# Two-slot gather buffer for the expert phase: index lists and row gathers run two experts ahead

A Trainium2 kernel in raw Bass, reviewed for correctness before it was run.

## The reference

~~~python
import numpy as np
import jax
import jax.numpy as jnp
def _softmax(x, axis=-1):
    return jax.nn.softmax(x, axis=axis)
def _gelu(x):
    return jax.nn.gelu(x, approximate=True)
def _silu(x):
    return jax.nn.silu(x)
def _sigmoid(x):
    return jax.nn.sigmoid(x)
def _layernorm(x, axis=-1, eps=1e-05):
    m = jnp.mean(x, axis=axis, keepdims=True)
    v = jnp.var(x, axis=axis, keepdims=True)
    return (x - m) / jnp.sqrt(v + eps)
def _scatter_add(tgt, idx, src, axis=0):
    return tgt.at[idx].add(src)
def _segment_sum(src, seg, n):
    return jax.ops.segment_sum(src, seg, n)
kernel_name = 'mk_seq_postln_d1_jaxref_r4_0fdc2e'
def setup_inputs(seed: int=0):
    np.random.seed(seed)
    _w = jnp.asarray
    def _L0_attn_setup():
        import jax, jax.numpy as jnp
        import numpy as np
        LN_EPS = 1e-05
        def _phi(x):
            return jax.nn.elu(x) + 1.0
        key = jax.random.key(seed)
        ks = jax.random.split(key, 5)
        B, N, D = (4, 2048, 256)
        s = 1.0 / np.sqrt(D)
        return {'H': jax.random.normal(ks[0], (B, N, D), dtype=jnp.float32), 'W_qkv': jax.random.normal(ks[1], (3 * D, D), dtype=jnp.float32) * s, 'b_qkv': jax.random.normal(ks[2], (3 * D,), dtype=jnp.float32) * 0.01, 'W_proj': jax.random.normal(ks[3], (D, D), dtype=jnp.float32) * s, 'b_proj': jax.random.normal(ks[4], (D,), dtype=jnp.float32) * 0.01, 'gamma': jnp.ones((D,), dtype=jnp.float32), 'beta': jnp.zeros((D,), dtype=jnp.float32)}
    _L0_attn_in = _L0_attn_setup()
    def _L0_ffn_setup():
        import jax, jax.numpy as jnp
        import numpy as np
        B, S, H = (4, 512, 256)
        E = 8
        GS = 2
        NG = E // GS
        F = int(H * 4 * (2.0 / 3.0))
        key = jax.random.key(seed)
        ks = jax.random.split(key, 7)
        sc_h = 1.0 / np.sqrt(H)
        sc_f = 1.0 / np.sqrt(F)
        return {'x': jax.random.normal(ks[0], (B, S, H), dtype=jnp.float32), 'Wr': jax.random.normal(ks[1], (H, E), dtype=jnp.float32) * sc_h, 'br': jnp.zeros((E,), dtype=jnp.float32), 'W_up': jax.random.normal(ks[2], (NG, H, F), dtype=jnp.float32) * sc_h, 'b_up': jax.random.normal(ks[3], (NG, F), dtype=jnp.float32) * 0.01, 'W_down': jax.random.normal(ks[4], (E, F, H), dtype=jnp.float32) * sc_f, 'b_down': jax.random.normal(ks[5], (E, H), dtype=jnp.float32) * 0.01}
    _L0_ffn_in = _L0_ffn_setup()
    _d = {'L0_attn_H': _L0_attn_in['H'], 'L0_attn_W_qkv': _L0_attn_in['W_qkv'], 'L0_attn_b_qkv': _L0_attn_in['b_qkv'], 'L0_attn_W_proj': _L0_attn_in['W_proj'], 'L0_attn_b_proj': _L0_attn_in['b_proj'], 'L0_attn_gamma': _L0_attn_in['gamma'], 'L0_attn_beta': _L0_attn_in['beta'], 'L0_ffn_Wr': _L0_ffn_in['Wr'], 'L0_ffn_br': _L0_ffn_in['br'], 'L0_ffn_W_up': _L0_ffn_in['W_up'], 'L0_ffn_b_up': _L0_ffn_in['b_up'], 'L0_ffn_W_down': _L0_ffn_in['W_down'], 'L0_ffn_b_down': _L0_ffn_in['b_down']}
    _x0 = _d['L0_attn_H']
    _d['L0_attn_H'] = jax.random.normal(jax.random.fold_in(jax.random.key(seed), 1), (1, 4096, 256), dtype=_x0.dtype)
    del _x0
    return _d
def reference(L0_attn_H, L0_attn_W_qkv, L0_attn_b_qkv, L0_attn_W_proj, L0_attn_b_proj, L0_attn_gamma, L0_attn_beta, L0_ffn_Wr, L0_ffn_br, L0_ffn_W_up, L0_ffn_b_up, L0_ffn_W_down, L0_ffn_b_down):
    def _L0_attn_ref(H, W_qkv, b_qkv, W_proj, b_proj, gamma, beta):
        import jax, jax.numpy as jnp
        import numpy as np
        LN_EPS = 1e-05
        def _phi(x):
            return jax.nn.elu(x) + 1.0
        B, N, D = H.shape
        num_heads = 16
        head_dim = D // num_heads
        residual = H
        qkv = jnp.einsum('bnd,ed->bne', H, W_qkv) + b_qkv
        qkv = qkv.reshape(B, N, 3, num_heads, head_dim).transpose(2, 0, 3, 1, 4)
        q, k, v = (qkv[0], qkv[1], qkv[2])
        q = _phi(q)
        k = _phi(k)
        kv = jnp.einsum('bhnd,bhnv->bhdv', k, v)
        k1 = k.sum(axis=2)
        qkv_out = jnp.einsum('bhnd,bhdv->bhnv', q, kv)
        qk1 = jnp.sum(q * k1[:, :, None, :], axis=-1, keepdims=True)
        out = qkv_out / jnp.clip(qk1, 1e-06, None)
        out = out.reshape(B, N, D)
        out = jnp.einsum('bnd,ed->bne', out, W_proj) + b_proj
        mu = out.mean(axis=-1, keepdims=True)
        var = out.var(axis=-1, keepdims=True)
        out = (out - mu) * jax.lax.rsqrt(var + LN_EPS) * gamma + beta
        return out + residual
    def _L0_ffn_ref(x, Wr, br, W_up, b_up, W_down, b_down):
        import jax, jax.numpy as jnp
        import numpy as np
        B, S, H = (4, 512, 256)
        E = 8
        GS = 2
        NG = E // GS
        F = int(H * 4 * (2.0 / 3.0))
        b, s, h = x.shape
        n_tok = b * s
        k = n_tok // E
        xf = x.reshape(n_tok, h)
        logits = xf @ Wr + br
        Sm = jax.nn.softmax(logits, axis=-1)
        G_t, idx_t = jax.lax.top_k(Sm.T, k)
        G = G_t.T
        idx = idx_t.T
        tokens = xf[idx]
        group = jnp.arange(E) // GS
        Wu = W_up[group]
        bu = b_up[group]
        mid = jax.nn.silu(jnp.einsum('keh,ehf->kef', tokens, Wu) + bu)
        out = jnp.einsum('kef,efh->keh', mid, W_down) + b_down
        y = jnp.zeros_like(xf).at[idx].add(G[..., None] * out)
        return y.reshape(b, s, h)
    x = L0_attn_H
    x = _layernorm(x + _L0_attn_ref(x, L0_attn_W_qkv, L0_attn_b_qkv, L0_attn_W_proj, L0_attn_b_proj, L0_attn_gamma, L0_attn_beta), axis=-1)
    x = _layernorm(x + _L0_ffn_ref(x, L0_ffn_Wr, L0_ffn_br, L0_ffn_W_up, L0_ffn_b_up, L0_ffn_W_down, L0_ffn_b_down), axis=-1)
    return x
_drawn_inputs = setup_inputs
def setup_inputs(seed=0):
    import zlib
    import numpy as np
    out = dict(_drawn_inputs(seed))
    spreads = {'L0_attn_gamma': (1.0, 0.2), 'L0_attn_beta': (0.0, 0.1), 'L0_ffn_br': (0.0, 0.1)}
    factors = {'L0_ffn_b_up': 25.214, 'L0_ffn_b_down': 8.0}
    for name, (base, spread) in spreads.items():
        noise = np.random.default_rng([zlib.crc32(name.encode()), seed]).standard_normal(out[name].shape)
        drawn = base * np.exp(spread * noise) if base else spread * noise
        out[name] = jnp.asarray(drawn.astype(out[name].dtype))
    for name, factor in factors.items():
        out[name] = (out[name] * factor).astype(out[name].dtype)
    return out
~~~

## The kernel before

This version passed the check below.

Parts that the change does not touch are left out, as marked.

~~~python
from contextlib import ExitStack
import numpy as np
import concourse.bass as bass
from concourse import mybir
P = 128
ALU = mybir.AluOpType
ACT = mybir.ActivationFunctionType
AX = mybir.AxisListType
F32 = mybir.dt.float32
BF16 = mybir.dt.bfloat16
I32 = mybir.dt.int32
N = 4096
D = 256
C = D // P
HEADS = 16
HD = D // HEADS
HH = HEADS // C
TB = 4
BLK = TB * P
NT = N // P
NB = NT // TB
E = 8
GS = 2
G = E // GS
F = int(D * 4 * (2.0 / 3.0))
FT = -(-F // P)
FR = F - (FT - 1) * P
KSEL = N // E
KT = KSEL // P
EPS = 1e-5
ROW = D + E
HC = D + 2
CH = 2 * P
NCH = N // CH
BITS = 30
RB = 2
ROUNDS = BITS // RB
LATE = E - GS
NORMS = NT + GS * KT
CAND = (1 << RB) - 1
HIGH = (BITS - 16) // RB
C_ID, C_HEAD, C_SAME, C_BEFORE, C_IOTA = (P * i for i in range(5))
C_HEAD8 = 5 * P
C_FOUR = C_HEAD8 + HH
C_TILE = C_FOUR + KT
C_PART = C_TILE + NT
C_HALF = C_PART + 1
C_EPS = C_HALF + 2 * TB
C_NEG = C_EPS + 2 * TB
C_PICK = C_NEG + 2 * TB
C_ALL = C_PICK + P
R_BK, R_BP, R_GAMMA, R_BETA = (D * i for i in range(4))
R_BR = 4 * D
R_ALL = R_BR + E
PER = N // 2 // P
PARTS = 3
HALF = PER // TB
def constants():
# ... lines 59 to 74 left out
    return c, np.tile(np.array(steps, np.int32), (P, 1))
def build(nc, x, xt, xtq, wqkv, bq, bv, wp, rows, wr, wup, bup, wdn, cst, steps, out):
    with ExitStack() as ctx:
        def sb(name, shape, dt=F32):
            return ctx.enter_context(nc.sbuf_tensor(name, shape, dt))
        def sem(name):
            return ctx.enter_context(nc.semaphore(name))
        table = nc.dram_tensor("table", [N, ROW], F32, kind="Internal").ap()
        ysum = nc.dram_tensor("ysum", [N, D], F32, kind="Internal").ap()
        ps = ctx.enter_context(nc.psum_tensor("ps", [P, 8, 512], F32))
# ... lines 85 to 127 left out
        sv = sb("sv", [P, CH])
        cand = sb("cand", [P, CAND], I32)
        thr = sb("thr", [P, 1 + CAND])
        cnt = sb("cnt", [P, CAND], BF16)
# ... lines 132 to 146 left out
        need = sb("need", [P, 1])
        slot_i = sb("slot_i", [P, CH], I32)
        part_i = sb("part_i", [P, CH], I32)
        part_f = sb("part_f", [P, E, NT], BF16)
        four_i = sb("four_i", [P, CH], I32)
        four_f = sb("four_f", [P, CH])
        dead = ht_all[:].rearrange("p c n -> p (c n)")
        mid = dead[:, 0:FT * KSEL].rearrange("p (f k) -> p f k", f=FT)
        hot = dead[:, FT * KSEL:FT * KSEL + NT * P // 2].bitcast(BF16).rearrange("p (k s) -> p k s", s=NT)
        spare = sb("spare", [P, 1])
        eq4 = sb("eq4", [P, NT, KT])
        pay = sb("pay", [P, NT, 2, KT], BF16)
        idp = sb("idp", [P, 2 * KT])
        idx = sb("idx", [P, 2, KT], I32)
        idx_add = sb("idx_add", [P, KT], I32)
        gate = sb("gate", [P, 2, KT])
        wup_s = sb("wup_s", [P, C, F])
        wdn_s = sb("wdn_s", [P, FT, D])
        xg = sb("xg", [P, KT, ROW])
        xgt = sb("xgt", [P, C, KSEL])
        yb = sb("yb", [P, KT, D])
        y_late = early[:, 0:KT * D].rearrange("p (j d) -> p j d", j=KT)
        y_last = early[:, 6 * KT * D:7 * KT * D].rearrange("p (j d) -> p j d", j=KT)
        o_late = early[:, KT * D:3 * KT * D].rearrange("p (k j d) -> p k j d", k=GS, j=KT)
        stats = early[:, 3 * KT * D:4 * KT * D]
        iotas = early[:, 4 * KT * D:4 * KT * D + P * NT // 2].bitcast(BF16).rearrange("p (k s) -> p k s", s=NT)
        fst = stats[:, 0:TB * 6].rearrange("p (t s) -> p t s", t=TB)
        fmv = stats[:, 32:32 + 2 * NORMS].rearrange("p (t s) -> p t s", s=2)
        fve, frs, fmr, fnm = (stats[:, at:at + NORMS] for at in range(32 + 2 * NORMS, 32 + 6 * NORMS, NORMS))
        s_stood = sem("s_stood")
        s_keyw = sem("s_keyw")
# ... lines 178 to 233 left out
        s_pick = sem("s_pick")
        s_pickmm = sem("s_pickmm")
        s_slot = sem("s_slot")
        s_spare = sem("s_spare")
        s_iotas = sem("s_iotas")
        s_wup = sem("s_wup")
        s_wdn = sem("s_wdn")
        s_eq4 = sem("s_eq4")
        s_hot = sem("s_hot")
        s_idmm = sem("s_idmm")
        s_idp = sem("s_idp")
        s_idx = sem("s_idx")
        s_gat = sem("s_gat")
        s_first = [sem(f"s_first{j}") for j in range(KT)]
        s_gate = sem("s_gate")
        s_xtmm = sem("s_xtmm")
        s_xt = sem("s_xt")
        s_umm = sem("s_umm")
        s_mid = sem("s_mid")
        s_midone = sem("s_midone")
        s_dmm = sem("s_dmm")
        s_y = sem("s_y")
        s_idadd = sem("s_idadd")
        s_ybfree = sem("s_ybfree")
        s_add = sem("s_add")
        s_yin = [sem(f"s_yin{i}") for i in range(NB)]
# ... lines 260 to 270 left out
        s_late = sem("s_late")
        ident = cs[:, C_ID:C_ID + P]
        table_t = table.rearrange("(s p) c -> p s c", p=P)
        ysum_t = ysum.rearrange("(s p) c -> p s c", p=P)
        out_t = out.rearrange("(s p) c -> p s c", p=P)
        x_t = x.rearrange("(s p) c -> p s c", p=P)
# ... lines 277 to 279 left out
        def pair_steps(eng, step):
            for j in range(4):
                step(0, j, "first")
            with eng.Fori(1, NB // 2 - 1) as i:
                for j in range(4):
                    step(i, j, "loop")
            for j in range(4):
                step(NB // 2 - 1, j, "last")
            for j in range(2):
                step(NB // 2, j, "drain")
        def tile_steps(eng, step):
            for kind, begin, end in (("attend", 0, HALF), ("begin", HALF, HALF + 1),
                                     ("second", HALF + 1, HALF + 2), ("both", HALF + 2, NB - 1),
                                     ("attended", NB - 1, NB), ("again", NB, NB + 1), ("rows", NB + 1, NB + HALF - 1),
                                     ("last", NB + HALF - 1, NB + HALF), ("drain", NB + HALF, NB + HALF + 1),
                                     ("end", NB + HALF + 1, NB + HALF + 2)):
                if end - begin == 1:
# ... lines 297 to 315 left out
        def _(sp):
            sp.dma_start(wqkv_s[:, :, D:2 * D], wqkv.rearrange("(c p) e -> p c e", p=P)[:, :, D:2 * D]).then_inc(s_keyw, 16)
            def load_block(i, half):
                b = 2 * i + half
                cols = bass.ds(b * BLK, BLK)
                sp.dma_start(ht_ring[:, half], xt_t[:, :, cols]).then_inc(s_ring[half], 16)
                sp.dma_start(h_all[:, bass.ds(b * TB, TB), 0:D], x_t[:, bass.ds(b * TB, TB), :]).then_inc(s_h[half], 16)
            sp.dma_start(ht_ring[:, 0], xt_t[:, :, 0:BLK]).then_inc(s_ring[0], 16)
            sp.dma_start(rw[:], rows).then_inc(s_rows, 16)
# ... lines 325 to 348 left out
            def load_up(g):
                sp.dma_start(wup_s[:], wup[bass.ds(g, 1)].rearrange("g (c p) f -> p (g c) f", p=P)).then_inc(s_wup, 16)
            def load_down(e):
                full = (FT - 1) * P
                sp.dma_start(wdn_s[:, 0:FT - 1, :],
                             wdn[bass.ds(e, 1), 0:full, :].rearrange("g (f p) d -> p (g f) d", p=P)).then_inc(s_wdn, 16)
                sp.dma_start(wdn_s[0:FR + 1, FT - 1:FT, :],
                             wdn[bass.ds(e, 1), full:F + 1, :].rearrange("g p d -> p g d")).then_inc(s_wdn, 16)
            load_up(0)
            load_down(0)
            def store(m, u):
                stand(sp, s_x1, TB * m + (u + 1 + TB))
                tile = TB * m + u
                sp.dma_start(table_t[:, bass.ds(tile, 1), 0:D], x1[:, u:u + 1, :]).then_inc(s_x1out[u], 16)
                sp.dma_start(ysum_t[:, bass.ds(tile, 1), :], x1[:, u:u + 1, :]).then_inc(s_x1out[u], 16)
            def regroup(row, t):
                sp.dma_start(att[:, t % TB:t % TB + 1, :], heads[:, bass.ds(row, 1), :]).then_inc(s_attin[t % TB], 16)
            def move(n, t, kind):
                row = TB * (n - HALF) + t
                if has_row(kind, t, 4):
                    store(n - HALF - 1, t)
                if has_row(kind, t, 0) and not (kind in ("begin", "again") if t == 0 else kind in ("attended", "last")):
                    if t == 1 and kind in ("begin", "again"):
                        sp.wait_ge(s_att, (PER if kind == "begin" else NT) + 2)
                    stand(sp, s_turnmm, row)
                    regroup(row + 3, t + 3)
            for t in range(TB):
                sp.sem_inc(s_x1out[t], 32)
            tile_steps(sp, move)
            sp.wait_ge(s_prob, 1)
            with nc.allow_non_contiguous_dma(reason="eight probabilities a token"):
                sp.dma_start(table_t[:, :, D:ROW], prob[:]).then_inc(s_probout, 16)
            for e in range(1, GS):
                sp.wait_ge(s_dmm, KT * e)
                load_down(e)
            with sp.Fori(1, G - 1) as g:
                stand(sp, s_umm, GS * FT * g)
                load_up(g)
                for k in range(GS):
                    stand(sp, s_dmm, GS * KT * g + KT * k)
                    load_down(GS * g + k)
            sp.wait_ge(s_umm, FT * LATE)
            load_up(G - 1)
            sp.wait_ge(s_dmm, KT * LATE)
            load_down(LATE)
            sp.wait_ge(s_ybfree, LATE + 1)
            sp.wait_ge(s_gat, 16 * KT * (E - 1))
            sp.wait_ge(s_ylate, 16 * KT)
            for b in range(NB):
                tiles = slice(b * TB, (b + 1) * TB)
                sp.dma_start(h_all[:, tiles, 0:D], ysum_t[:, tiles, :]).then_inc(s_yin[b], 16)
            def store_block(b):
                tiles = slice(b * TB, (b + 1) * TB)
                sp.dma_start(out_t[:, tiles, :], h_all[:, tiles, 0:D]).then_inc(s_out, 16)
            for b in range(2):
                sp.wait_ge(s_fin, TB * (b + 1))
                store_block(b)
            sp.wait_ge(s_dmm, KT * (E - 1))
            load_down(E - 1)
# ... lines 408 to 413 left out
            for b in range(NB - 2, NB):
                sp.wait_ge(s_fin_last, TB * (b - NB + 3))
                store_block(b)
            sp.wait_ge(s_late, 16 * GS * KT)
        @block.tensor
        def _(pe):
            def keys(i, j, kind):
# ... lines 421 to 431 left out
                if has(kind, j, 2):
                    back = j - 2
                    pe.wait_ge(s_key, 4 * i + (back + 1))
                    if j % 2 == 0:
                        if j == 0:
                            pe.wait_ge(s_h[1], 16 * i)
                        else:
                            pe.wait_ge(s_h[0], 16 * i + 16)
                    for u in range(2):
                        for c in range(C):
                            begins = kind == "first" and back == 0 and u == 0
                            ends_ = kind == "drain" and j == 1 and u == 1
                            mm = pe.matmul(ps[:, 2 + c, 0:HC], key[:, back % 4, u, c * P:(c + 1) * P],
# ... lines 445 to 475 left out
            def turn_tiles(n, t, kind):
# ... lines 477 to 480 left out
                if has_row(kind, t, 0):
                    if kind in ("begin", "again"):
                        pe.wait_ge(s_att, (PER if kind == "begin" else NT) + 2)
                        source = heads[:, row, :]
                    else:
                        pe.wait_ge(s_attin[t], 16 * (n - HALF) - (16 if kind in ("rows", "last") else 0))
                        source = att[:, t, :]
                    for c in range(C):
# ... lines 489 to 497 left out
            def tokens(n, t, kind):
                row = TB * (n - HALF) + t
                if attends(kind):
# ... lines 501 to 506 left out
                    mm.then_inc(s_amm, 1)
                if not (kind == "begin" and t == 0):
                    turn_tiles(n, t, kind)
                if has_row(kind, t, 6):
                    pe.wait_ge(s_turned, row + 1)
                    for c in range(C):
                        mm = pe.matmul(ps[:, 7, bass.ds((row - 6) * E, E)], turned[:, (t - 1) % TB, C + c, :], wr_s[:, c, :],
                                       start=(c == 0), stop=(c == C - 1))
                    mm.then_inc(s_lmm, 1)
                if has_row(kind, t, 1):
                    pe.wait_ge(s_turned, row + 1)
                    pe.wait_ge(s_zg, row)
                    bank = ps[:, 5 + (t - 1) % 2, 0:D]
                    pe.matmul(bank, pick_parts[:], bp_parts[:], start=True, stop=False)
                    for c in range(C):
                        mm = pe.matmul(bank, turned[:, (t - 1) % TB, c, :], wp_s[:, c, :], start=False, stop=(c == C - 1))
                    mm.then_inc(s_zmm, 1)
                if prefetches(kind) and t < C:
# ... lines 525 to 534 left out
            for h in range(2):
                mm = pe.transpose(ps[:, 0, h * P:(h + 1) * P], prob[:, h * NCH:(h + 1) * NCH, :].rearrange("p i e -> p (i e)"), ident)
            mm.then_inc(s_svmm, 1)
            with pe.Fori(0, ROUNDS // 5) as turn:
                for k in range(5):
                    pe.wait_ge(s_cnt, 5 * turn + (k + 1))
                    pe.matmul(ps[:, 1, 0:CAND], same[:], cnt[:], start=True, stop=True).then_inc(s_tot, 1)
            pe.wait_ge(s_sel, 1)
            pe.matmul(ps[:, 1, 0:1], same[:], totals[:, 0:1], start=True, stop=True)
            pe.matmul(ps[:, 1, 1:3], before[:], totals[:], start=True, stop=True).then_inc(s_tot, 1)
            pe.wait_ge(s_pick, 11)
            for h in range(2):
                mm = pe.transpose(ps[:, 0, h * P:(h + 1) * P], place[:, h * P:(h + 1) * P], ident)
            mm.then_inc(s_pickmm, 1)
            def lists(e):
                pe.wait_ge(s_hot, e + 1)
                for s in range(NT):
                    mm = pe.matmul(ps[:, 6, 0:2 * KT], hot[:, :, s], pay[:, s].rearrange("p w k -> p (w k)"),
                                   start=(s == 0), stop=(s == NT - 1))
                mm.then_inc(s_idmm, 1)
            def turn(e, first=False):
                if not first:
                    pe.wait_ge(s_gat, 16 * KT * e)
                for k in range(KT):
                    if first:
                        pe.wait_ge(s_first[k], 16)
                    for c in range(C):
                        mm = pe.transpose(ps[:, 2 + c, k * P:(k + 1) * P], xg[:, k, c * P:(c + 1) * P], ident)
                mm.then_inc(s_xtmm, 1)
            def expert(g, k, last):
                e = GS * g + k
                if not last:
                    lists(e + 1)
                pe.wait_ge(s_xt, C * e + C)
                if k == 0:
                    pe.wait_ge(s_wup, 16 * g + 16)
                for f in range(FT):
                    width = P if f < FT - 1 else FR
                    pe.wait_ge(s_mid, e * FT + (f + 1))
                    for c in range(C):
                        mm = pe.matmul(ps[0:width, f % 2, :], wup_s[:, c, f * P:f * P + width], xgt[:, c, :],
                                       start=(c == 0), stop=(c == C - 1))
                    mm.then_inc(s_umm, 1)
                if not last:
                    turn(e + 1)
                pe.wait_ge(s_wdn, 32 * e + 32)
                for j in range(KT):
                    if last:
                        bank = (4, 5, 2, 3)[j]
                    else:
                        bank = 4 + j % 2
                    if not last or j < 2:
                        pe.wait_ge(s_y, e * KT + (j + 1))
                    for f in range(FT):
                        rows_ = P if f < FT - 1 else FR + 1
                        if j == 0:
                            pe.wait_ge(s_mid, e * FT + (f + 3))
                        mm = pe.matmul(ps[:, bank, 0:D], mid[0:rows_, f, j * P:(j + 1) * P], wdn_s[0:rows_, f, :],
                                       start=(f == 0), stop=(f == FT - 1))
                    mm.then_inc(s_dmm, 1)
            lists(0)
            turn(0, True)
            pe.wait_ge(s_midone, 1)
            with pe.Fori(0, G - 1) as g:
                for k in range(GS):
                    expert(g, k, False)
            for k in range(GS):
                expert(G - 1, k, k == GS - 1)
        @block.vector
        def _(dve):
            dve.memset(h_all[:, :, D:HC], 1.0).then_inc(s_ones, 1)
            dve.sem_inc(s_kx, 2)
            def keys(i, j, kind):
                if has(kind, j, 0):
                    dve.wait_ge(s_kmm, 4 * i + (j + 1))
                    if kind != "first" or j >= 2:
                        dve.wait_ge(s_key, 4 * i + (j - 1))
                    dve.tensor_tensor(kx[:, j % 2, :].rearrange("p (u d) -> p u d", u=2),
                                      ps[:, j % 2, :].rearrange("p (u d) -> p u d", u=2),
                                      rw[:, R_BK:R_BK + D].unsqueeze(1).to_broadcast([P, 2, D]), ALU.add).then_inc(s_kx, 1)
                if has(kind, j, 1):
                    dve.wait_ge(s_kexp, 4 * i + j)
                    b = (j - 1) % 2
                    dve.scalar_tensor_tensor(out=key[:, (j - 1) % 4].rearrange("p u d -> p (u d)"), in0=kx[:, b, :], scalar=0.0,
                                             in1=kexp[:, b, :], op0=ALU.max, op1=ALU.add).then_inc(s_key, 1)
                if kind in ("loop", "last"):
                    double(4 * i + (j - 4))
            def double(pair):
                dve.wait_ge(s_khmm, pair + 1)
                tiles = h_all[:, bass.ds(2 * pair, 2), 0:D]
                dve.scalar_tensor_tensor(out=tiles, in0=tiles, scalar=2.0,
                                         in1=rw[:, R_BETA:R_BETA + D].unsqueeze(1).to_broadcast([P, 2, D]),
                                         op0=ALU.mult, op1=ALU.add).then_inc(s_x2b, 1)
            dve.wait_ge(s_rows, 16)
# ... lines 629 to 660 left out
            dve.tensor_tensor(kvk[:, :, 0:P], ps[:, 6, 0:D].rearrange("p (c v) -> p c v", c=C),
                              cs[:, C_HEAD:C_HEAD + P].unsqueeze(1).to_broadcast([P, C, P]), ALU.mult).then_inc(s_kv, 1)
            dve.tensor_copy(pick_parts[:], cs[0:PARTS * 32, C_PICK:C_PICK + P]).then_inc(s_parts, 1)
            dve.tensor_copy(same[:], cs[:, C_SAME:C_SAME + P])
# ... lines 665 to 718 left out
            dve.tensor_tensor(lg[:], ps[:, 7, 0:NT * E].rearrange("p (s e) -> p s e", e=E),
                              rw[:, R_BR:R_BR + E].unsqueeze(1).to_broadcast([P, NT, E]), ALU.add).then_inc(s_lg, 1)
            dve.wait_ge(s_lg, 1)
            dve.tensor_reduce(mx[:], lg[:], AX.X, ALU.max).then_inc(s_soft, 1)
            dve.wait_ge(s_soft, 1)
            dve.tensor_tensor(prob[:], lg[:], mx[:].unsqueeze(2).to_broadcast(wide), ALU.subtract).then_inc(s_soft, 1)
            dve.memset(mid[0:64, FT - 1, :], 1.0).then_inc(s_midone, 1)
            dve.wait_ge(s_exp, 1)
# ... lines 727 to 729 left out
            dve.wait_ge(s_soft, 4)
            dve.tensor_tensor(prob[:], lg[:], mx[:].unsqueeze(2).to_broadcast(wide), ALU.mult).then_inc(s_prob, 1)
            dve.wait_ge(s_svmm, 1)
            dve.tensor_copy(sv[:], ps[:, 0, 0:CH]).then_inc(s_high, 1)
            dve.wait_ge(s_high, 1)
            dve.tensor_copy(sv_high[:], sv[:].bitcast(BF16).rearrange("p (n h) -> p n h", h=2)[:, :, 1]).then_inc(s_cand, 1)
            def search(r, values, out_):
# ... lines 737 to 740 left out
                for q in range(CAND):
                    last = dve.tensor_scalar(out_[:, q, :], values, cand[:, q:q + 1].bitcast(F32), 0.0, ALU.is_ge, ALU.add,
                                             accum_out=cnt[:, q:q + 1])
                last.then_inc(s_cnt, 1)
                dve.wait_ge(s_tot, r + 1)
                dve.scalar_tensor_tensor(out=thr[:, 1:1 + CAND], in0=ps[:, 1, 0:CAND], scalar=KSEL - 0.5,
# ... lines 747 to 778 left out
            dve.wait_ge(s_pickmm, 1)
            dve.tensor_scalar(slot_i[:], ps[:, 0, 0:CH], -1.0, None, ALU.add).then_inc(s_slot, 1)
            dve.wait_ge(s_slot, 1)
            dve.tensor_scalar(part_i[:], slot_i[:], KT.bit_length() - 1, None, ALU.arith_shift_right).then_inc(s_slot, 1)
            dve.tensor_scalar(four_i[:], slot_i[:], KT - 1, None, ALU.bitwise_and).then_inc(s_slot, 1)
            dve.wait_ge(s_slot, 3)
            dve.tensor_copy(part_f[:], part_i[:].rearrange("p (s e) -> p e s", e=E)).then_inc(s_slot, 1)
            dve.tensor_copy(four_f[:], four_i[:]).then_inc(s_slot, 1)
            dve.wait_ge(s_slot, 5)
            def spread(e):
                shape = [P, NT, KT]
                part = part_f[:, bass.ds(e, 1), :]
                four = four_f[:].rearrange("p (s e) -> p s e", e=E)[:, :, bass.ds(e, 1)]
                dve.tensor_tensor(eq4[:], four.to_broadcast(shape),
                                  cs[:, C_FOUR:C_FOUR + KT].unsqueeze(1).to_broadcast(shape), ALU.is_equal).then_inc(s_eq4, 1)
                dve.wait_ge(s_eq4, e + 1)
                dve.tensor_tensor(pay[:, :, 0, :], eq4[:], cs[:, C_TILE:C_TILE + NT].unsqueeze(2).to_broadcast(shape), ALU.mult)
                dve.tensor_scalar(pay[:, :, 1, :], eq4[:], cs[:, C_PART:C_PART + 1], None, ALU.mult)
                dve.tensor_tensor(hot, part.to_broadcast([P, P, NT]), iotas, ALU.is_equal).then_inc(s_hot, 1)
            def numbers(e, k):
                dve.wait_ge(s_idmm, e + 1)
                dve.tensor_copy(idp[:], ps[:, 6, 0:2 * KT]).then_inc(s_idp, 1)
                dve.wait_ge(s_idp, e + 1)
                dve.scalar_tensor_tensor(out=idx[:, k, :], in0=idp[:, 0:KT], scalar=float(P), in1=idp[:, KT:2 * KT],
                                         op0=ALU.mult, op1=ALU.add).then_inc(s_idx, 1)
            def gates(e, k, first=False):
                if first:
                    for j in range(KT):
                        dve.wait_ge(s_first[j], 16)
                else:
                    dve.wait_ge(s_gat, 16 * KT * e)
                dve.tensor_copy(gate[:, k, :].unsqueeze(2), xg[:, :, bass.ds(D + e, 1)]).then_inc(s_gate, 1)
            def expert(g, k):
                e = GS * g + k
                numbers(e + 1, 1 - k)
                spread(e + 2)
                gates(e + 1, 1 - k)
                dve.wait_ge(s_ybfree, e + 1)
                dve.tensor_copy(idx_add[:], idx[:, k, :]).then_inc(s_idadd, 1)
                for j in range(KT):
                    dve.wait_ge(s_dmm, KT * e + (j + 1))
                    dve.tensor_scalar(yb[:, j, :], ps[:, 4 + j % 2, 0:D], gate[:, k, j:j + 1], None, ALU.mult).then_inc(s_y, 1)
            dve.sem_inc(s_y, 2)
            dve.wait_ge(s_iotas, 1)
            spread(0)
            numbers(0, 0)
            spread(1)
            gates(0, 0, True)
            with dve.Fori(0, G - 1) as g:
                for k in range(GS):
                    expert(g, k)
            def moments(first, row, count):
                if first:
                    dve.wait_ge(s_fmv, first)
                for t in range(count):
                    dve.bn_stats(fst[:, t, :], row(t)).then_inc(s_fst, 1)
                for t in range(count):
                    dve.wait_ge(s_fst, first + t + 1)
                    dve.bn_aggr(fmv[:, first + t, :], fst[:, t, :]).then_inc(s_fmv, 1)
            def block_moments(b):
                dve.wait_ge(s_yin[b], 16)
                moments(b * TB, lambda t: h_all[:, b * TB + t, 0:D], TB)
            def late_sum(e, j, out_):
                bank = (4, 5, 2, 3)[j] if e == E - 1 else 4 + j % 2
                dve.wait_ge(s_dmm, KT * e + (j + 1))
                dve.scalar_tensor_tensor(out=out_[:, j, :], in0=ps[:, bank, 0:D], scalar=gate[:, e - LATE, j:j + 1],
                                         in1=y_late[:, j, :], op0=ALU.mult, op1=ALU.add).then_inc(s_y, 1)
            numbers(E - 1, 1)
            gates(E - 1, 1)
            dve.wait_ge(s_add, 16 * KT * LATE)
            dve.wait_ge(s_ylate, 16 * KT)
            late_sum(LATE, 0, yb)
            for j in range(1, KT):
                late_sum(LATE, j, yb)
                block_moments(j - 1)
            block_moments(KT - 1)
            for b in range(KT, NB):
                block_moments(b)
            dve.wait_ge(s_y, KT * (LATE + 1) + 2)
            moments(NT, lambda t: yb[:, t, :], KT)
            for tile in range(NT - 2 * TB, NT):
# ... lines 860 to 868 left out
        def _(act):
            def keys(i, j, kind):
                if not has(kind, j, 0):
                    return
                act.wait_ge(s_kx, 4 * i + (j + 3))
                if kind != "first" or j >= 2:
                    act.wait_ge(s_key, 4 * i + (j - 1))
                act.activation(kneg[:, j % 2, :], kx[:, j % 2, :], ACT.Relu, scale=-1.0).then_inc(s_kneg, 1)
# ... lines 877 to 883 left out
            def tokens(n, t, kind):
                tile = TB * (n - HALF) + t
                first = 0 if has_row(kind, t, 0) else C
                last = 2 * C if has_row(kind, t, 5) else C
                if first < last:
                    act.wait_ge(s_turnmm, tile + 1)
                    act.copy(turned[:, t, first:last, :].rearrange("p c k -> p (c k)"), ps[:, 4, first * P:last * P]).then_inc(s_turned, 1)
                if has_row(kind, t, 4):
                    act.wait_ge(s_shift2, tile - 3)
# ... lines 893 to 905 left out
            act.activation(lg[:], prob[:], ACT.Exp).then_inc(s_exp, 1)
            act.copy(iotas, cs[:, C_IOTA:C_IOTA + P].unsqueeze(2).to_broadcast([P, P, NT])).then_inc(s_iotas, 1)
            act.activation(spare[:], cs[:, C_PART:C_PART + 1], ACT.Silu).then_inc(s_spare, 1)
            def turn(e):
                act.wait_ge(s_xtmm, e + 1)
                for c in range(C):
                    act.copy(xgt[:, c, :], ps[:, 2 + c, :]).then_inc(s_xt, 1)
            def up(g, e, f):
                width = P if f < FT - 1 else FR
                stand(act, s_umm, FT * e + (f + 1))
                act.activation(mid[0:width, f, :], ps[0:width, f % 2, :], ACT.Silu,
                               bias=bup_s[0:width, bass.ds(g, 1), f:f + 1].rearrange("p a f -> p (a f)")).then_inc(s_mid, 1)
            def expert(g, k, last):
                e = GS * g + k
                for f in range(FT):
# ... lines 921 to 947 left out
        def _(pool):
            def tokens(n, t, kind):
                tile = TB * (n - HALF) + t
                first = 0 if has_row(kind, t, 1) else 1
                last = 2 if has_row(kind, t, 3) else 1
                if first < last:
                    if last == 2:
                        pool.wait_ge(s_mv2, tile - 2)
                    if first == 0:
                        pool.wait_ge(s_mv, tile)
                    pool.tensor_tensor(ve[:, t, first:last], mv[:, t, first:last, 1], cs[:, C_EPS:C_EPS + last - first],
                                       ALU.add).then_inc(s_ve, 1)
                    if last == 2:
                        pool.tensor_tensor(nm[:, t:t + 1], mv[:, t, 1, 0:1], cs[:, C_NEG:C_NEG + 1], ALU.mult).then_inc(s_nm, 1)
                    pool.wait_ge(s_ve, tile)
                    pool.tensor_tensor(rstd[:, t, first:last], ve[:, t, first:last], cs[:, C_HALF:C_HALF + last - first],
                                       ALU.pow).then_inc(s_rs, 1)
                if last == 2:
                    pool.wait_ge(s_nm, tile - 2)
                    pool.wait_ge(s_rs, tile)
                    pool.tensor_tensor(shift2[:, t:t + 1], nm[:, t:t + 1], rstd[:, t, 1:2], ALU.mult).then_inc(s_shift2, 1)
            pool.wait_ge(s_rows, 16)
            for pair in range(NT // 2 - 4, NT // 2):
                tiles = h_all[:, 2 * pair:2 * pair + 2, 0:D]
                pool.wait_ge(s_khmm, pair + 1)
                pool.tensor_tensor(tiles, tiles, tiles, ALU.add).then_inc(s_x2late, 1)
                pool.wait_ge(s_x2late, 2 * (pair - NT // 2 + 4) + 1)
                pool.tensor_tensor(tiles, tiles, rw[:, R_BETA:R_BETA + D].unsqueeze(1).to_broadcast([P, 2, D]),
                                   ALU.add).then_inc(s_x2late, 1)
            pool.wait_ge(s_wts, 16 * 9)
            tile_steps(pool, tokens)
            for t in range(TB):
                pool.wait_ge(s_x1out[t], 32 * NB + 32)
            pool.wait_ge(s_probout, 16)
            def gather(e, k, slot_used):
                if slot_used:
                    pool.wait_ge(s_xtmm, e)
                    pool.wait_ge(s_gate, e)
                stand(pool, s_idx, e + 1)
                for j in range(KT):
                    pool.indirect_dma_start(out=xg[:, j, :], out_offset=None, in_=table[:, :],
                                            in_offset=bass.IndirectOffsetOnAxis(ap=idx[:, k, j:j + 1], axis=0)).then_inc(s_gat if slot_used else s_first[j], 16)
            def add_rows(e):
                pool.wait_ge(s_y, KT * e + (KT + 2))
                stand(pool, s_idadd, e + 1)
                for j in range(KT):
                    pool.indirect_dma_start(out=ysum[:, :], out_offset=bass.IndirectOffsetOnAxis(ap=idx_add[:, j:j + 1], axis=0),
                                            in_=yb[:, j, :], in_offset=None, compute_op=ALU.add).then_inc(s_add, 16)
            pool.sem_inc(s_ybfree, 1)
            gather(0, 0, False)
            gather(1, 1, True)
            with pool.Fori(0, G - 1) as g:
                for k in range(GS):
                    e = GS * g + k
                    add_rows(e)
                    gather(e + 2, k, True)
                    pool.wait_ge(s_add, 16 * KT * e + 16 * KT)
                    pool.sem_inc(s_ybfree, 1)
            def factors(first, count):
                at = slice(first, first + count)
                pool.wait_ge(s_fmv, first + count)
                pool.tensor_tensor(fve[:, at], fmv[:, at, 1], cs[:, C_EPS:C_EPS + count], ALU.add).then_inc(s_fve, count)
                pool.wait_ge(s_fve, first + count)
                pool.tensor_tensor(frs[:, at], fve[:, at], cs[:, C_HALF:C_HALF + count], ALU.pow).then_inc(s_frs, count)
                pool.wait_ge(s_frs, first + count)
                pool.tensor_tensor(fmr[:, at], fmv[:, at, 0], frs[:, at], ALU.mult).then_inc(s_fmr, count)
                pool.wait_ge(s_fmr, first + count)
                pool.tensor_tensor(fnm[:, at], fmr[:, at], cs[:, C_NEG:C_NEG + count], ALU.mult).then_inc(s_fnm, count)
            def late_rows(k):
                for j in range(KT):
                    pool.indirect_dma_start(out=y_late[:, j, :], out_offset=None, in_=ysum[:, :],
                                            in_offset=bass.IndirectOffsetOnAxis(ap=idx[:, k, j:j + 1], axis=0)).then_inc(s_ylate, 16)
            pool.wait_ge(s_ybfree, LATE + 1)
            late_rows(0)
            for b in range(KT):
                factors(b * TB, TB)
            for b in range(NB):
                pool.wait_ge(s_yin[b], 16)
            pool.wait_ge(s_y, KT * (LATE + 1) + 2)
            for j in range(KT):
                pool.indirect_dma_start(out=ysum[:, :], out_offset=bass.IndirectOffsetOnAxis(ap=idx[:, 0, j:j + 1], axis=0),
                                        in_=yb[:, j, :], in_offset=None).then_inc(s_into, 16)
            factors(KT * TB, 2 * TB)
            factors(KT * TB + 2 * TB, 2 * TB)
            pool.wait_ge(s_into, 16 * KT)
            late_rows(1)
            factors(NT, KT)
            def late_out(k, j):
                pool.wait_ge(s_fin, NT - 2 * TB + KT * k + j + 1)
                pool.indirect_dma_start(out=out[:, :], out_offset=bass.IndirectOffsetOnAxis(ap=idx[:, k, j:j + 1], axis=0),
                                        in_=o_late[:, k, j, :], in_offset=None).then_inc(s_late, 16)
            pool.wait_ge(s_out, 16 * NB)
            for j in range(KT):
# ... lines 1041 to 1045 left out
def kernel(L0_attn_H, L0_attn_W_qkv, L0_attn_b_qkv, L0_attn_W_proj, L0_attn_b_proj, L0_attn_gamma, L0_attn_beta,
# ... lines 1047 to 1075 left out
    for name, a in ins.items():
        a = np.ascontiguousarray(a)
        arrays[name] = a
        args.append(nc.dram_tensor(name, a.shape, mybir.dt.from_np(a.dtype), kind="ExternalInput").ap())
    args.append(nc.dram_tensor("out", (N, D), F32, kind="ExternalOutput").ap())
# ... lines 1081 to 1084 left out
~~~

## The change

The change takes the token gather off the critical path of the expert loop. `xg` and `idx_add` become two-slot buffers, and `s_gat` becomes one semaphore per slot. The index list of expert e+2 is then built while expert e computes, and its rows are gathered before the scatter-add of expert e is issued. `s_ybfree` starts at 2, so an index copy may run one scatter-add ahead while `yb` still waits for the previous add to finish.

~~~diff
--- before.py
+++ after.py
@@ -157,13 +157,13 @@
         eq4 = sb("eq4", [P, NT, KT])
         pay = sb("pay", [P, NT, 2, KT], BF16)
         idp = sb("idp", [P, 2 * KT])
         idx = sb("idx", [P, 2, KT], I32)
-        idx_add = sb("idx_add", [P, KT], I32)
+        idx_add = sb("idx_add", [P, 2, KT], I32)
         gate = sb("gate", [P, 2, KT])
         wup_s = sb("wup_s", [P, C, F])
         wdn_s = sb("wdn_s", [P, FT, D])
-        xg = sb("xg", [P, KT, ROW])
+        xg = sb("xg", [P, 2, KT, ROW])
         xgt = sb("xgt", [P, C, KSEL])
         yb = sb("yb", [P, KT, D])
         y_late = early[:, 0:KT * D].rearrange("p (j d) -> p j d", j=KT)
         y_last = early[:, 6 * KT * D:7 * KT * D].rearrange("p (j d) -> p j d", j=KT)
@@ -242,9 +242,9 @@
         s_hot = sem("s_hot")
         s_idmm = sem("s_idmm")
         s_idp = sem("s_idp")
         s_idx = sem("s_idx")
-        s_gat = sem("s_gat")
+        s_gat = [sem(f"s_gat{i}") for i in range(2)]
         s_first = [sem(f"s_first{j}") for j in range(KT)]
         s_gate = sem("s_gate")
         s_xtmm = sem("s_xtmm")
         s_xt = sem("s_xt")
@@ -390,10 +390,10 @@
             sp.wait_ge(s_umm, FT * LATE)
             load_up(G - 1)
             sp.wait_ge(s_dmm, KT * LATE)
             load_down(LATE)
-            sp.wait_ge(s_ybfree, LATE + 1)
-            sp.wait_ge(s_gat, 16 * KT * (E - 1))
+            sp.wait_ge(s_ybfree, LATE + 2)
+            sp.wait_ge(s_gat[1], 16 * KT * G)
             sp.wait_ge(s_ylate, 16 * KT)
             for b in range(NB):
                 tiles = slice(b * TB, (b + 1) * TB)
                 sp.dma_start(h_all[:, tiles, 0:D], ysum_t[:, tiles, :]).then_inc(s_yin[b], 16)
@@ -551,21 +551,19 @@
                 for s in range(NT):
                     mm = pe.matmul(ps[:, 6, 0:2 * KT], hot[:, :, s], pay[:, s].rearrange("p w k -> p (w k)"),
                                    start=(s == 0), stop=(s == NT - 1))
                 mm.then_inc(s_idmm, 1)
-            def turn(e, first=False):
+            def turn(g, slot, first=False):
                 if not first:
-                    pe.wait_ge(s_gat, 16 * KT * e)
+                    pe.wait_ge(s_gat[slot], 16 * KT * g + 16 * KT)
                 for k in range(KT):
                     if first:
                         pe.wait_ge(s_first[k], 16)
                     for c in range(C):
-                        mm = pe.transpose(ps[:, 2 + c, k * P:(k + 1) * P], xg[:, k, c * P:(c + 1) * P], ident)
+                        mm = pe.transpose(ps[:, 2 + c, k * P:(k + 1) * P], xg[:, slot, k, c * P:(c + 1) * P], ident)
                 mm.then_inc(s_xtmm, 1)
-            def expert(g, k, last):
+            def expert(g, k, last, ahead):
                 e = GS * g + k
-                if not last:
-                    lists(e + 1)
                 pe.wait_ge(s_xt, C * e + C)
                 if k == 0:
                     pe.wait_ge(s_wup, 16 * g + 16)
                 for f in range(FT):
@@ -574,10 +572,12 @@
                     for c in range(C):
                         mm = pe.matmul(ps[0:width, f % 2, :], wup_s[:, c, f * P:f * P + width], xgt[:, c, :],
                                        start=(c == 0), stop=(c == C - 1))
                     mm.then_inc(s_umm, 1)
+                if ahead:
+                    lists(e + 2)
                 if not last:
-                    turn(e + 1)
+                    turn(g, 1 - k)
                 pe.wait_ge(s_wdn, 32 * e + 32)
                 for j in range(KT):
                     if last:
                         bank = (4, 5, 2, 3)[j]
@@ -592,15 +592,16 @@
                         mm = pe.matmul(ps[:, bank, 0:D], mid[0:rows_, f, j * P:(j + 1) * P], wdn_s[0:rows_, f, :],
                                        start=(f == 0), stop=(f == FT - 1))
                     mm.then_inc(s_dmm, 1)
             lists(0)
-            turn(0, True)
+            lists(1)
+            turn(0, 0, True)
             pe.wait_ge(s_midone, 1)
             with pe.Fori(0, G - 1) as g:
                 for k in range(GS):
-                    expert(g, k, False)
+                    expert(g, k, False, True)
             for k in range(GS):
-                expert(G - 1, k, k == GS - 1)
+                expert(G - 1, k, k == GS - 1, False)
         @block.vector
         def _(dve):
             dve.memset(h_all[:, :, D:HC], 1.0).then_inc(s_ones, 1)
             dve.sem_inc(s_kx, 2)
@@ -800,31 +801,34 @@
                 dve.tensor_copy(idp[:], ps[:, 6, 0:2 * KT]).then_inc(s_idp, 1)
                 dve.wait_ge(s_idp, e + 1)
                 dve.scalar_tensor_tensor(out=idx[:, k, :], in0=idp[:, 0:KT], scalar=float(P), in1=idp[:, KT:2 * KT],
                                          op0=ALU.mult, op1=ALU.add).then_inc(s_idx, 1)
-            def gates(e, k, first=False):
+            def gates(g, e, k, first=False):
                 if first:
                     for j in range(KT):
                         dve.wait_ge(s_first[j], 16)
                 else:
-                    dve.wait_ge(s_gat, 16 * KT * e)
-                dve.tensor_copy(gate[:, k, :].unsqueeze(2), xg[:, :, bass.ds(D + e, 1)]).then_inc(s_gate, 1)
+                    dve.wait_ge(s_gat[k], 16 * KT * g + 16 * KT)
+                dve.tensor_copy(gate[:, k, :].unsqueeze(2), xg[:, k, :, bass.ds(D + e, 1)]).then_inc(s_gate, 1)
             def expert(g, k):
                 e = GS * g + k
-                numbers(e + 1, 1 - k)
+                dve.wait_ge(s_ybfree, e + 1)
+                dve.tensor_copy(idx_add[:, k, :], idx[:, k, :]).then_inc(s_idadd, 1)
                 spread(e + 2)
-                gates(e + 1, 1 - k)
-                dve.wait_ge(s_ybfree, e + 1)
-                dve.tensor_copy(idx_add[:], idx[:, k, :]).then_inc(s_idadd, 1)
+                dve.wait_ge(s_idadd, e + 1)
+                numbers(e + 2, k)
+                gates(g, e + 1, 1 - k)
+                dve.wait_ge(s_ybfree, e + 2)
                 for j in range(KT):
                     dve.wait_ge(s_dmm, KT * e + (j + 1))
                     dve.tensor_scalar(yb[:, j, :], ps[:, 4 + j % 2, 0:D], gate[:, k, j:j + 1], None, ALU.mult).then_inc(s_y, 1)
             dve.sem_inc(s_y, 2)
             dve.wait_ge(s_iotas, 1)
             spread(0)
             numbers(0, 0)
             spread(1)
-            gates(0, 0, True)
+            numbers(1, 1)
+            gates(0, 0, 0, True)
             with dve.Fori(0, G - 1) as g:
                 for k in range(GS):
                     expert(g, k)
             def moments(first, row, count):
@@ -842,10 +846,9 @@
                 bank = (4, 5, 2, 3)[j] if e == E - 1 else 4 + j % 2
                 dve.wait_ge(s_dmm, KT * e + (j + 1))
                 dve.scalar_tensor_tensor(out=out_[:, j, :], in0=ps[:, bank, 0:D], scalar=gate[:, e - LATE, j:j + 1],
                                          in1=y_late[:, j, :], op0=ALU.mult, op1=ALU.add).then_inc(s_y, 1)
-            numbers(E - 1, 1)
-            gates(E - 1, 1)
+            gates(G - 1, E - 1, 1)
             dve.wait_ge(s_add, 16 * KT * LATE)
             dve.wait_ge(s_ylate, 16 * KT)
             late_sum(LATE, 0, yb)
             for j in range(1, KT):
@@ -978,30 +981,30 @@
             tile_steps(pool, tokens)
             for t in range(TB):
                 pool.wait_ge(s_x1out[t], 32 * NB + 32)
             pool.wait_ge(s_probout, 16)
-            def gather(e, k, slot_used):
+            def gather(e, k, slot_used, first=False):
                 if slot_used:
-                    pool.wait_ge(s_xtmm, e)
-                    pool.wait_ge(s_gate, e)
+                    pool.wait_ge(s_xtmm, e - 1)
+                    pool.wait_ge(s_gate, e - 1)
                 stand(pool, s_idx, e + 1)
                 for j in range(KT):
-                    pool.indirect_dma_start(out=xg[:, j, :], out_offset=None, in_=table[:, :],
-                                            in_offset=bass.IndirectOffsetOnAxis(ap=idx[:, k, j:j + 1], axis=0)).then_inc(s_gat if slot_used else s_first[j], 16)
-            def add_rows(e):
+                    pool.indirect_dma_start(out=xg[:, k, j, :], out_offset=None, in_=table[:, :],
+                                            in_offset=bass.IndirectOffsetOnAxis(ap=idx[:, k, j:j + 1], axis=0)).then_inc(s_first[j] if first else s_gat[k], 16)
+            def add_rows(e, k):
                 pool.wait_ge(s_y, KT * e + (KT + 2))
                 stand(pool, s_idadd, e + 1)
                 for j in range(KT):
-                    pool.indirect_dma_start(out=ysum[:, :], out_offset=bass.IndirectOffsetOnAxis(ap=idx_add[:, j:j + 1], axis=0),
+                    pool.indirect_dma_start(out=ysum[:, :], out_offset=bass.IndirectOffsetOnAxis(ap=idx_add[:, k, j:j + 1], axis=0),
                                             in_=yb[:, j, :], in_offset=None, compute_op=ALU.add).then_inc(s_add, 16)
-            pool.sem_inc(s_ybfree, 1)
-            gather(0, 0, False)
-            gather(1, 1, True)
+            pool.sem_inc(s_ybfree, 2)
+            gather(0, 0, False, True)
+            gather(1, 1, False)
             with pool.Fori(0, G - 1) as g:
                 for k in range(GS):
                     e = GS * g + k
-                    add_rows(e)
                     gather(e + 2, k, True)
+                    add_rows(e, k)
                     pool.wait_ge(s_add, 16 * KT * e + 16 * KT)
                     pool.sem_inc(s_ybfree, 1)
             def factors(first, count):
                 at = slice(first, first + count)
@@ -1016,9 +1019,9 @@
             def late_rows(k):
                 for j in range(KT):
                     pool.indirect_dma_start(out=y_late[:, j, :], out_offset=None, in_=ysum[:, :],
                                             in_offset=bass.IndirectOffsetOnAxis(ap=idx[:, k, j:j + 1], axis=0)).then_inc(s_ylate, 16)
-            pool.wait_ge(s_ybfree, LATE + 1)
+            pool.wait_ge(s_ybfree, LATE + 2)
             late_rows(0)
             for b in range(KT):
                 factors(b * TB, TB)
             for b in range(NB):
~~~

## The check

The check is the build for the chip, then a run in the instruction-level simulator with its race detector on. The run must end, and the outputs must be finite and agree with the reference within bounds. The ways it can end:

A. it passes
B. a data race: two accesses to the same memory (SBUF, PSUM or DRAM) that nothing orders, a PSUM bank conflict among them
C. a semaphore race: a wait that different increments can meet, or an increment or clear that is not ordered with a wait and can change what the wait sees
D. deadlock or hang: instructions wait on each other for ever, whether the build finds the cycle, the simulator stops, or the run times out
E. NaN or inf turns up in an output or on the way
F. wrong values: finite, but they differ from the reference by more than the check allows
G. a read of memory that was never written or still holds another tile's data, or an access out of bounds
H. the build refuses the kernel: no space, an operand or instruction that the hardware rules do not allow, or a check of the builder such as low-precision accumulation
I. the chip stops the program with an error

## The review, before the run

Numbers used: G = 4, GS = 2, KT = 4, E = 8, LATE = 6. The loops cover e = 0..5, and experts 6 and 7 are peeled.

**Gather semaphores.** Slot 0 receives gathers 0, 2, 4, 6. The first counts on `s_first`, so gathers 2, 4, 6 bring `s_gat[0]` to 64, 128, 192. Slot 1 receives gathers 1, 3, 5, 7, which bring `s_gat[1]` to 64, 128, 192, 256. PE `turn(g, 1 - k)` and DVE `gates(g, e + 1, 1 - k)` wait for 64g + 64. With k = 0 that is gather 2g+1, and with k = 1 it is gather 2g+2; both match. The peeled `turn(3, 1)`, `gates(G - 1, E - 1, 1)` and SP's `16 * KT * G` all want 256. The next gather on a slot is issued only after both readers have passed their waits, so partial DMA increments cannot mix.

**`xg` reuse.** Gather(e+2) waits `s_xtmm` >= e+1, which is `turn(e)`, and `s_gate` >= e+1, which is `gates(e)`. Those are the two readers of that slot. Gather(1) needs neither wait because slot 1 is fresh.

**`idx`.** `numbers(e + 2, k)` overwrites the indices of expert e. DVE has already waited for gather(e) in `gates`, and `dve.wait_ge(s_idadd, e + 1)` proves that the copy into `idx_add` has ended. The copy itself reads an `idx` written two experts earlier, with several completed DVE waits between. At the end slot 0 holds expert 6 and slot 1 expert 7, as `late_rows` and `late_out` expect.

**`idx_add` and `yb`.** After add(n), `s_ybfree` is n+3. The copy waits for e+1, so add(e-2), the last reader of that slot, is over. The `yb` write waits for e+2, so add(e-1) is over. Six adds end at 8 = `LATE + 2`, which SP and Pool both wait for.

**`hot`, `pay`, `eq4`, bank 6.** `spread(e + 2)` no longer follows `numbers(e + 1)` in the same expert. That call ran in the previous expert, or in the prologue as `numbers(1, 1)`, and waited `s_idmm` >= e+2, so `lists(e + 1)` has finished reading. `lists(e + 2)` waits `s_hot` >= e+3, which follows the DVE read of bank 6 in `numbers(e + 1)`. There are eight spreads, eight lists and eight numbers, in order.

**`gate`, the least obvious ordering.** Formerly gather(e+1) waited for `gates(e)`, which proved the write before `yb` of expert e read it. Gather(e+1) now proves only `gates(e-1)`. DVE however waits for `s_eq4` of `spread(e + 2)`, a later instruction of the same in-order engine. The kernel already relies on that kind of completion for `pay`, which has no increment of its own. For expert 6, `s_add` >= 384 follows the `yb` writes of expert 5, which come after `gates(6)`.

**Deadlock.** In the prologue, `lists(1)` needs `spread(1)`, which needs `numbers(0, 0)`, which needs `lists(0)`; Pool is not involved. In the loop, `lists(e + 2)` needs DVE to have finished `yb` of expert e-1, whose down matmuls precede it on PE. Gather(e+2) needs `numbers(e + 2)`, which needs only PE's up matmuls and list and add(e-2). Add(e) follows, and DVE's `yb` of expert e needs only gather(e+1) and add(e-1), both from earlier Pool trips. No cycle remains.

**Banks 2 and 3, `xgt`.** `turn(e + 1)` still follows the up matmuls, which waited `s_xt`, so ACT has emptied the banks. Safe.

**DRAM.** Adds remain serialized by `s_add`. Gathers read `table`, not `ysum`. Safe.

**Shapes and space.** `xg[:, k, :, bass.ds(D + e, 1)]` is [P, KT, 1] and matches `gate`. `xg` grows by 4224 bytes a partition and one semaphore is added. The full SBUF total and the hidden lines cannot be checked here, so space and a stale use of `xg` or `s_gat` keep a small chance.

**Numerics.** Arithmetic and the order of adds are unchanged.

The place that deserves the least trust is the `gate` read, whose proof now rests on in-order completion behind `s_eq4`.

Chances: A 0.88, B 0.04, C 0.015, D 0.02, E 0.005, F 0.01, G 0.01, H 0.015, I 0.005.

Forecast: A

## The result

The version failed with a data race.

~~~text
RaceCondition: Single-core race (core 0)
WRITE(gate) without proper synchronization with prior op READ(gate) which is DVE instruction #567, but this WRITE is only synchronized with DVE instructions through #566.
Prior Instruction I-3119 : DVE TensorScalarPtr wait:S[s_dmm]>=R[DVE_tmp_3116] out=[dt.float32@yb_set+512:[[1024, 128], [1, 256]]] in=[dt.float32@ps_set+2048:[[4096, 128], [1, 256]], dt.float32@gate_set+6:[[8, 128], [1, 1]]] op0=AluOpType.mult reverse0=False op1=AluOpType.bypass reverse1=False apply_transpose=False is_tensor_scalar_addr=False is_scalar_tensor_tensor=False is_tensor_tensor_scan=False negate_second_output=False  update:S[s_y]++1
Current Instruction I-3127 : DVE TensorCopy wait:S[s_gat1]>=256 out=[dt.float32@gate_set+4:[[8, 128], [1, 4]]] in=[dt.float32@xg_set+1319:[[2112, 128], [264, 4]]]  update:S[s_gate]++1
~~~

## The repair

A later version passed the same check. Against the failing version:

~~~diff
--- before.py
+++ after.py
@@ -801,18 +801,19 @@
                 dve.tensor_copy(idp[:], ps[:, 6, 0:2 * KT]).then_inc(s_idp, 1)
                 dve.wait_ge(s_idp, e + 1)
                 dve.scalar_tensor_tensor(out=idx[:, k, :], in0=idp[:, 0:KT], scalar=float(P), in1=idp[:, KT:2 * KT],
                                          op0=ALU.mult, op1=ALU.add).then_inc(s_idx, 1)
             def gates(g, e, k, first=False):
                 if first:
                     for j in range(KT):
                         dve.wait_ge(s_first[j], 16)
                 else:
+                    dve.wait_ge(s_y, KT * e - (KT - 2))
                     dve.wait_ge(s_gat[k], 16 * KT * g + 16 * KT)
                 dve.tensor_copy(gate[:, k, :].unsqueeze(2), xg[:, k, :, bass.ds(D + e, 1)]).then_inc(s_gate, 1)
             def expert(g, k):
                 e = GS * g + k
                 dve.wait_ge(s_ybfree, e + 1)
                 dve.tensor_copy(idx_add[:, k, :], idx[:, k, :]).then_inc(s_idadd, 1)
                 spread(e + 2)
                 dve.wait_ge(s_idadd, e + 1)
                 numbers(e + 2, k)
~~~

## Why

**The place.** The tool's addresses identify both instructions.

- The write goes to `gate_set+4`, four elements, which is slot 1 of `gate = sb("gate", [P, 2, KT])`. Its source is `xg_set+1319`. Slot 1 of `xg` starts at KT × ROW = 4 × 264 = 1056, and 1319 − 1056 = 263 = D + 7.
- It waits for `S[s_gat1]>=256`. Inside the loop, slot 1 is waited for at most up to 64 × 2 + 64 = 192. So the write is the peeled `gates(G - 1, E - 1, 1)`, for expert 7.
- The read uses `gate_set+6`, `yb_set+512` and bank 4 (`ps_set+2048`), which is slot 1 at j = 2 in DVE's `expert`. The last expert in the loop with k = 1 is e = 5.

So the conflict is a write after a read. The product of expert 5 reads its gate, and the peeled copy overwrites that slot with the gates of expert 7.

**Before the change.** Pool ran `add_rows(e)` and then `gather(e + 2, k, True)`. Gather 7 was therefore issued after `pool.wait_ge(s_y, KT * e + (KT + 2))` with e = 5, which is 26. `s_y` starts at 2, so 26 means all 24 products had finished. The gather's semaphore carried this proof to `gates`. In addition, `numbers(E - 1, 1)` stood just before the peeled `gates`, and its `s_idp` wait was for a DVE instruction issued after those products.

**After the change.** Gather 7 is issued before `add_rows(5)`. The last `s_y` wait Pool has passed is that of `add_rows(4)`, 22, which means 20 products. `numbers(E - 1, 1)` has also gone from in front of the peeled `gates`.

The best proof left comes through PE. The product at e = 5, j = 3 waited for `s_dmm` >= 24. PE reached that after `pe.wait_ge(s_y, e * KT + (j + 1))`, which is 24, or 22 products: everything through e = 5, j = 1. That fits "only synchronized with DVE instructions through #566", with #567 the product at j = 2. The product at j = 3 is equally unproved; the tool stopped at the first.

**Why the loop trips were accepted.** In trip e, `gates(g, e + 1, 1 - k)` overwrites the gates of expert e−1. It stands behind `dve.wait_ge(s_idadd, e + 1)`, and the copy that raises `s_idadd` follows the products of e−1 on the same engine. The tool counts DVE instructions "through" a number, so this covers them. The peeled call has no such wait after the loop.

**The repair.** One line, `dve.wait_ge(s_y, KT * e - (KT - 2))`, removes the fault. For e = 7 it is 28 − 2 = 26, which is all 24 products. Called from trip e, with argument e + 1, it is 4e + 2, the 4e products of experts 0 to e−1. For argument 1 it is 2, the starting value.

This is a real order, not a silencing: DVE now waits for the completion of the instructions that read the slot. It cannot deadlock, because those products stand earlier in DVE's own order. It also leaves the early gather in place. Inside the loop the line adds nothing the tool had asked for. A wait of 26 before the peeled call alone should suffice (not run).

The two slots of `xg` and `idx_add`, the split `s_gat` and the new `s_ybfree` counts are unchanged in the passing version and are not the fault.

**Not settled.** The instruction numbers cannot be counted out, since lines are left out. That #566 is the product at j = 1 rests on the semaphore arithmetic and agrees with the message.

## On a chip

Nothing shown settles whether a chip would give wrong values. The Trainium skill's page on DVE state across instructions describes one in-order queue, while its VectorE page reports stale data for a same-engine read after a write without a semaphore; neither gives a measurement for a write after a read between two instructions. Here the product at j = 3 stands between the named read and the overwrite, but the read at j = 3 is followed directly by it, so harm is neither shown nor excluded.

## The review in hindsight

The review named `gate` as the place of least trust but examined only one direction. Its paragraph asks whether "the write before `yb` of expert e read it" is proved, which is a read after a write. It never asks who may overwrite a slot that expert e−1 still reads, although it asked that question for `xg`, `idx`, `idx_add` and `yb`.

It also saw the new Pool order, "Add(e) follows", and used it only for deadlock. The code showed what the old order had carried: `add_rows(e)` waits on `s_y`, so a gather issued behind it proved that the products of expert e were finished. With the order turned round, gather 7 proves 20 products, not 24.

The defence "DVE however waits for `s_eq4` of `spread(e + 2)`" holds inside `expert`. The peeled `gates(G - 1, E - 1, 1)` has no `spread` between the loop's last product and itself, and the diff deletes `numbers(E - 1, 1)` from just that spot. "There are eight spreads, eight lists and eight numbers, in order" counts the calls without asking which waits left with the moved one. Listing the waits between the loop's last product and the peeled copy leaves only `s_gat[1]` >= 256.

## What to carry to other kernels

When a change issues a producer earlier, list every order that its old position gave for free: a wait that stood in front of it may also have protected buffers the producer does not touch. For each reused slot check both directions, the write before its read and the last read before the next write, also when both are on one engine. Trace peeled calls separately, because the waits that protect a loop trip may not stand in front of them, and a deleted call takes its waits with it.
